# A change to a kernel

A Trainium2 kernel in raw Bass. Each change is traced through the code before it is run; then its result is given, and at the end why.

## The inputs

From the reference program:

~~~python
kernel_name = 'mk_gnn_resnorm_d4_gnn_r16_9bc49c'
~~~

The reference program's inputs, by name, type and shape:

~~~text
x: float32 [3125, 128]
src: int32 [50000]
dst: int32 [50000]
edge_attr_128: float32 [50000, 128]
edge_weight: float32 [50000]
L0_gnn_W1: float32 [128, 128]
L0_gnn_b1: float32 [128]
L0_gnn_W2: float32 [128, 128]
L0_gnn_b2: float32 [128]
L0_gnn_W3: float32 [128, 128]
L0_gnn_b3: float32 [128]
L1_gnn_weight_l: float32 [128, 128]
L1_gnn_weight_r: float32 [128, 128]
L1_gnn_att: float32 [1, 4, 32]
L1_gnn_bias: float32 [128]
L2_gnn_W_f: float32 [384, 128]
L2_gnn_b_f: float32 [128]
L2_gnn_W_s: float32 [384, 128]
L2_gnn_b_s: float32 [128]
L3_gnn_conv_W: float32 [10, 128, 128]
L3_gnn_conv_b: float32 [10, 128]
L3_gnn_ln_g: float32 [10, 128]
L3_gnn_ln_b: float32 [10, 128]
L3_gnn_res_W: float32 [128, 128]
L3_gnn_res_b: float32 [128]
L3_gnn_res_g: float32 [128]
L3_gnn_res_beta: float32 [128]
~~~

## The kernel

This version passes the check below. Parts that the changes do not touch are left out, as marked.

~~~python
import numpy as np
import concourse.bass as bass
from concourse import mybir
F32 = mybir.dt.float32
I32 = mybir.dt.int32
BF16 = mybir.dt.bfloat16
ALU = mybir.AluOpType
ACT = mybir.ActivationFunctionType
AX = mybir.AxisListType
N = 3125
E = 50000
D = 128
T = 125
NS = N // T
G = 6
NG = -(-N // G)
EB = 512
PARTS = 3
# ... lines 19 to 25 left out
class Order:
    def __init__(self, eng, sem):
        self.eng, self.sem, self.n, self.base = eng, sem, 0, 0
# ... lines 29 to 32 left out
class Semaphores:
    def __init__(self, nc):
        self.nc, self.taken, self.c, self.stages = nc, [], {}, 0
    def take(self, name):
        self.taken.append(self.nc.alloc_semaphore(name))
        return self.taken[-1]
# ... lines 39 to 47 left out
def dram_scratch(nc):
    return {
# ... lines 50 to 54 left out
        "breaks": nc.dram_tensor("segment_break_rows", [4, KP, 128], BF16).ap(),
        "p_src": nc.dram_tensor("gate_source_rows", [N, 2 * D], F32).ap(),
    }
def constants(nc, c):
    s_c = c["sems"].take("constants_step")
# ... lines 60 to 80 left out
BW = 450
GB = BW // G
NSP = -(-N // BW)
# ... lines 84 to 91 left out
def edge_lanes(nc, c, d, x_src, x_dst, x_w, x, columns):
    from contextlib import ExitStack
    with ExitStack() as ctx:
        def sb(name, shape, dt=F32):
            return ctx.enter_context(nc.sbuf_tensor(name, shape, dt))
        def pb(name, shape, dt=F32):
            return ctx.enter_context(nc.psum_tensor(name, shape, dt))
# ... lines 99 to 150 left out
         s_lt, s_tab, s_p, s_lx, s_xt, s_xc) = (c["sems"].take("lanes_" + n) for n in names)
        s_row = [c["sems"].take(f"search_row_gathered_{k}") for k in range(GC)]
        s_gl = [c["sems"].take(f"lanes_gathered_{k}") for k in range(GC)]
        s_fix = c["sems"].take("lanes_made_local")
# ... lines 155 to 225 left out
                t = nc.tensor.transpose(p_t[:, s // 4 % GC, s % 4, 0:T], xn[:, s, :], c["ident"][0:T, 0:T])
# ... lines 227 to 246 left out
                    m = nc.tensor.transpose(p_t[:, k, w, :], lanes[:, k, :, w], c["ident"][:, :])
# ... lines 248 to 311 left out
def build_adjacency(nc, c, d, stage, ly):
    from contextlib import ExitStack
    with ExitStack() as ctx:
        def sb(name, shape, dt=F32):
            return ctx.enter_context(nc.sbuf_tensor(name, shape, dt))
# ... lines 317 to 342 left out
         s_af, s_ao, s_d, s_v, s_in, s_rt, s_n, s_t, s_c) = (c["sems"].take("build_" + n) for n in names)
        s_st = c["adj_stored"]
# ... lines 345 to 524 left out
    def sb(name, shape, dt=F32):
        return nc.alloc_sbuf_tensor(name, shape, dt)
    return {
        "sems": Semaphores(nc),
# ... lines 529 to 534 left out
        "x_t": sb("x_t", [128, N]), "h_t": sb("h_t", [128, N]),
    }
CW = 500
# ... lines 538 to 541 left out
HEADS, HF = 4, 32
SLOPE = 0.2
LOG_EXP = "natural_log_exp_and_others"
def scope(nc, stack):
    def sb(name, shape, dt=F32):
        return stack.enter_context(nc.sbuf_tensor(name, shape, dt))
# ... lines 548 to 559 left out
KC = KP // 4
OUTSIDE = 4000
class EdgePath:
    def __init__(self, nc, c, d, ctx, x_src, x_dst, room):
        sb, pb = scope(nc, ctx)
# ... lines 565 to 572 left out
        self.after = sb("pairs_up_to_tile", [NS - 1, 1])
        self.unit, self.shift = (room[:, NS * D + k * KP:NS * D + (k + 1) * KP] for k in range(2))
        self.passed = room[0:NS - 1, NS * D + 2 * KP:NS * D + 3 * KP]
        self.work = sb("path_work", [128, 16 * 128])
# ... lines 577 to 583 left out
        self.ps = pb("path_psum", [128, 3, 512])
# ... lines 585 to 589 left out
            c["sems"].take("path_" + n) for n in names)
# ... lines 591 to 598 left out
    def stores(self, act, n):
# ... lines 600 to 625 left out
    def tensor(self, pe, n):
        nc, c, ps = self.nc, self.c, self.ps
        turned = ps[0:KC, 1:3, :].rearrange("k w (a e) -> k w a e", a=4)
# ... lines 629 to 661 left out
                    m = nc.tensor.transpose(turned[:, w, a, :], self.differs[:, w, a * KC:(a + 1) * KC], c["ident"][:, :])
# ... lines 663 to 668 left out
                    m = nc.tensor.matmul(turned[0:1, w, a, 0:KC], self.breaks[:, 2 + w, a, e:e + 1], c["ident"][0:KC, 0:KC], start=True, stop=True)
            m.then_inc(self.s_pt, 1)
    def vector(self, dve, n):
        c, ps, vec, breaks = self.c, self.ps, self.nc.vector, self.breaks
        turned = ps[0:KC, 1:3, :].rearrange("k w (a e) -> k w a e", a=4)
# ... lines 674 to 695 left out
        if n == 6:
            dve.wait_ge(self.s_pd, 1)
            vec.tensor_tensor(c["pair_dst"][:, :], ps[:, 2, 0:KP], self.shift[:, :], ALU.subtract).then_inc(self.s_dl, 1)
            dve.wait_ge(self.s_pr, 1)
            vec.tensor_copy(c["pair_src"][:, :], ps[:, 0, 0:KP]).then_inc(self.s_dl, 1)
        if n == 8:
            dve.wait_ge(self.s_tr, 1)
            vec.tensor_copy(self.dstt[:, :, :].rearrange("k a e -> k (a e)"), ps[0:KC, 1, :]).then_inc(self.s_tc, 1)
            dve.wait_ge(self.s_nb, 1)
            for w, k in enumerate((2, 0)):
                vec.tensor_tensor(self.differs[:, w, :], ps[:, k, 0:KP], c["pair_dst"][:, :], ALU.not_equal).then_inc(self.s_bm, 1)
        if n == 10:
            dve.wait_ge(self.s_bt, 1)
            vec.tensor_scalar(breaks[:, 0:2, :, :].rearrange("k w a e -> k w (a e)"), ps[0:KC, 1:3, :], NEG, None, ALU.mult).then_inc(self.s_bs, 1)
# ... lines 710 to 712 left out
                vec.tensor_tensor_scan(breaks[:, 3, a, ::-1], breaks[:, 1, a, ::-1], breaks[:, 1, a, ::-1], 0.0, ALU.min, ALU.min).then_inc(self.s_ba, 1)
            dve.wait_ge(self.s_ba, 8)
            vec.tensor_copy(self.broken[:, :, :, :], breaks[:, :, :, :]).then_inc(self.s_bc, 1)
        if n == 12:
            dve.wait_ge(self.s_pt, 1)
            vec.tensor_copy(c["lane_passes"][0:1, :, :].rearrange("o w (a k) -> o w a k", a=4), turned[0:1, :, :, 0:KC])
SPANS = [(k, min(BW, N - k)) for k in range(0, N, BW)]
# ... lines 720 to 727 stand in the diff
    def __init__(self, nc, c, ctx, tag, weights, vectors, norm, ring=None):
        sb, _ = scope(nc, ctx)
        self.c, self.tag, self.norm, self.weights, self.vectors = c, tag, norm, weights, vectors
        self.held = 0 if ring is None else HELD
        self.L = L = len(weights)
        self.nv = len(vectors)
        self.w = sb(tag + "_weights", [128, L, D])
        self.rows = sb(tag + "_vector_rows", [self.nv * L, D])
        self.ring = ring
        self.loads = 16 * (L + sum(len(v) for v in vectors))
        self.s_first = []
        if ring is not None:
            self.take_weights()
            self.take()
    def take_weights(self):
        self.s_w = self.c["sems"].take(self.tag + "_weights_loaded")
    def take(self):
        self.s_a = [self.c["sems"].take(f"{self.tag}_adjacency_loaded_{k}") for k in range(2)]
    def make_ring(self, nc, ctx):
        sb, _ = scope(nc, ctx)
        self.ring = sb(self.tag + "_adjacency", [128, 2, NS, BW])
        self.take()
        self.s_first = [self.c["sems"].take(f"{self.tag}_first_adjacency_loaded_{k}") for k in range(FIRST_PARTS)]
# ... lines 751 to 753 left out
    def load_layer(self, eng, l):
        eng.dma_start(self.w[:, l, :], self.weights[l]).then_inc(self.s_w, 16)
        for r, v in enumerate(self.vectors):
            eng.dma_start(self.rows[r * self.L + l:r * self.L + l + 1, :], v[l].unsqueeze(0)).then_inc(self.s_w, 16)
# ... lines 758 to 760 left out
    def begin_ring(self, eng, d):
        for k, sem in enumerate(self.s_first):
            part = slice(k * NS // FIRST_PARTS, (k + 1) * NS // FIRST_PARTS)
            eng.dma_start(self.ring[:, 0, part, :], d["adj"][0][:, part, :]).then_inc(sem, 16)
        self.load(eng, d, 1)
    def wait_loaded(self, pe, n, s):
        if n == 0 and self.s_first:
            if s * FIRST_PARTS % NS == 0:
                pe.wait_ge(self.s_first[s * FIRST_PARTS // NS], 16)
# ... lines 770 to 779 stand in the diff
        (self.s_t, self.s_c, self.s_sq, self.s_vr, self.s_ln, self.s_dv, self.s_o, self.s_e) = (c["sems"].take(f"{tag}_{n}") for n in (
            "sum_ready", "centred", "squares_ready", "variance_ready", "log_ready", "deviation_ready", "out", "eps_ready"))
    def use(self, center, variance):
        self.center, self.variance = center, variance
    def tensor_center(self, pe, j):
        n = SPANS[j][1]
        pe.wait_ge(self.s_t, j + 1)
        if j >= 1:
            pe.wait_ge(self.s_o, j)
        self.nc.tensor.matmul(self.center[:, 0:n], self.c["center_w"][:, :], self.t[:, j % 2, 0:n], start=True, stop=True).then_inc(self.s_c, 1)
    def tensor_variance(self, pe, j):
        n = SPANS[j][1]
        pe.wait_ge(self.s_sq, j + 1)
        self.nc.tensor.matmul(self.variance[:, 0:n], self.c["mean_w"][:, :], self.sq[:, 0:n], start=True, stop=True).then_inc(self.s_vr, 1)
    def scalar(self, act, j):
        n = SPANS[j][1]
        sq = self.sq[:, 0:n]
        self.nc.scalar.preload_act_table_set(LOG_EXP)
        act.wait_ge(self.s_e, 1)
        act.wait_ge(self.s_c, j + 1)
        if j >= 1:
            act.wait_ge(self.s_o, j)
        self.nc.scalar.activation(sq, self.center[:, 0:n], ACT.Square).then_inc(self.s_sq, 1)
        act.wait_ge(self.s_vr, j + 1)
        self.nc.scalar.activation(sq, self.variance[:, 0:n], ACT.Ln, bias=self.eps[:, 0:1]).then_inc(self.s_ln, 1)
        act.wait_ge(self.s_ln, j + 1)
        self.nc.scalar.activation(sq, sq, ACT.Exp, scale=-0.5).then_inc(self.s_dv, 1)
    def vector(self, dve, j):
        c0, n = SPANS[j]
        if j == 0:
            self.nc.vector.memset(self.eps[:, :], EPS).then_inc(self.s_e, 1)
        self.nc.vector.tensor_tensor(self.t[:, j % 2, 0:n], self.other[:, c0:c0 + n], self.c["h_t"][:, c0:c0 + n], ALU.add).then_inc(self.s_t, 1)
        dve.wait_ge(self.s_dv, j + 1)
        self.nc.vector.tensor_tensor(self.c["x_t"][:, c0:c0 + n], self.center[:, 0:n], self.sq[:, 0:n], ALU.mult).then_inc(self.s_o, 1)
class NormHead:
    def __init__(self, nc, c, tag):
        self.nc, self.c = nc, c
        (self.s_t, self.s_c, self.s_sq, self.s_vr, self.s_ln, self.s_dv, self.s_o) = (c["sems"].take(f"{tag}_{n}") for n in (
            "sum_ready", "centred", "squares_ready", "variance_ready", "log_ready", "deviation_ready", "out"))
    def use(self, t, sq, center, variance, eps):
        self.t, self.sq, self.center, self.variance, self.eps = t, sq, center, variance, eps
    def tensor_center(self, pe, j):
        n = SPANS[j][1]
        pe.wait_ge(self.s_t, j + 1)
        if j >= 2:
            pe.wait_ge(self.s_o, j - 1)
        self.nc.tensor.matmul(self.center[j % 2][:, 0:n], self.c["center_w"][:, :], self.t[:, j % 2, 0:n], start=True, stop=True).then_inc(self.s_c, 1)
    def tensor_variance(self, pe, j):
        n = SPANS[j][1]
        pe.wait_ge(self.s_sq, j + 1)
        if j >= 2:
            pe.wait_ge(self.s_ln, j - 1)
        self.nc.tensor.matmul(self.variance[j % 2][:, 0:n], self.c["mean_w"][:, :], self.sq[j % 2][:, 0:n], start=True, stop=True).then_inc(self.s_vr, 1)
    def scalar_squares(self, act, j):
        n = SPANS[j][1]
        act.wait_ge(self.s_c, j + 1)
        if j >= 2:
            act.wait_ge(self.s_o, j - 1)
        self.nc.scalar.activation(self.sq[j % 2][:, 0:n], self.center[j % 2][:, 0:n], ACT.Square).then_inc(self.s_sq, 1)
    def scalar_deviation(self, act, j):
        sq = self.sq[j % 2][:, 0:SPANS[j][1]]
        act.wait_ge(self.s_vr, j + 1)
        self.nc.scalar.activation(sq, self.variance[j % 2][:, 0:SPANS[j][1]], ACT.Ln, bias=self.eps[:, 0:1]).then_inc(self.s_ln, 1)
        act.wait_ge(self.s_ln, j + 1)
        self.nc.scalar.activation(sq, sq, ACT.Exp, scale=-0.5).then_inc(self.s_dv, 1)
    def vector_sum(self, dve, j):
        c0, n = SPANS[j]
        if j >= 2:
            dve.wait_ge(self.s_c, j - 1)
        self.nc.vector.scalar_tensor_tensor(self.t[:, j % 2, 0:n], self.c["x_t"][:, c0:c0 + n], 2.0, self.c["h_t"][:, c0:c0 + n], ALU.mult, ALU.add).then_inc(self.s_t, 1)
    def vector_out(self, dve, j):
# ... lines 851 to 882 stand in the diff
class TablesTail:
    def __init__(self, nc, c, d, ctx, norm, weights, rows, room, path):
        sb, _ = scope(nc, ctx)
        self.nc, self.c, self.norm, self.weights, self.rows, self.table = nc, c, norm, weights, rows, d["h_r"]
        self.w = sb("gat_weights", [128, 2 * D])
        self.rest = path.work[0:T, 3 * BW:3 * BW + WIDE * D].rearrange("r (t f) -> r t f", t=WIDE)
        self.out = path.floats[0:T, :, :, :]
        self.room = room[0:T, 0:NS * D].rearrange("r (s f) -> r s f", s=NS)
        self.s_w, self.s_m, self.s_p, self.s_r, self.s_c = (c["sems"].take("gat_" + n) for n in (
            "weights_loaded", "tiles_multiplied", "parts_ready", "rest_ready", "sources_copied"))
        self.s_st = [c["sems"].take(f"gat_sources_stored_{k}") for k in range(2)]
    def use(self, ps):
        self.target, self.source = ps[0:T, 0, :, :], ps[0:T, 1, :, :]
    def load(self, eng):
        for k, w in enumerate(self.weights):
            eng.dma_start(self.w[:, k * D:(k + 1) * D], w).then_inc(self.s_w, 16)
    def tensor(self, pe, j):
        if j == 0:
            pe.wait_ge(self.s_w, 32)
        else:
            pe.wait_ge(self.s_r, 2 * j - 1)
        pe.wait_ge(self.norm.s_o, j + 1)
        for t, ps in enumerate((self.target, self.source)):
            for k, s in enumerate(READY[j]):
                i = self.nc.tensor.matmul(ps[:, k, :], self.c["x_t"][:, s * T:(s + 1) * T], self.w[:, t * D:(t + 1) * D], start=True, stop=True)
            i.then_inc(self.s_m, 1)
    def scalar(self, act, j):
        s0, n = READY[j][0], len(READY[j])
        act.wait_ge(self.s_m, 2 * j + 1)
        self.nc.scalar.copy(self.rows[:, 0, s0:s0 + n, :], self.target[:, 0:n, :]).then_inc(self.s_p, 1)
        for p in (1, 2):
            act.wait_ge(self.s_r, 2 * j + p)
            self.nc.scalar.copy(self.rows[:, p, s0:s0 + n, :], self.rest[:, 0:n, :]).then_inc(self.s_p, 1)
    def vector(self, dve, j):
        s0, n = READY[j][0], len(READY[j])
        dve.wait_ge(self.s_m, 2 * j + 2)
        if j >= 2:
            dve.wait_ge(self.s_st[j % 2], j // 2 * 16)
        self.nc.vector.tensor_copy(self.out[:, j % 2, 0:n, :], self.source[:, 0:n, :]).then_inc(self.s_c, 1)
        dve.wait_ge(self.s_p, 3 * j + 1)
        self.nc.vector.tensor_tensor(self.rest[:, 0:n, :], self.target[:, 0:n, :], self.rows[:, 0, s0:s0 + n, :], ALU.subtract).then_inc(self.s_r, 1)
        dve.wait_ge(self.s_p, 3 * j + 2)
        self.nc.vector.tensor_tensor(self.rest[:, 0:n, :], self.rest[:, 0:n, :], self.rows[:, 1, s0:s0 + n, :], ALU.subtract).then_inc(self.s_r, 1)
    def store(self, sp, j):
        s0, n = READY[j][0], len(READY[j])
        sp.wait_ge(self.s_c, j + 1)
        sp.dma_start(self.table[s0 * T:(s0 + n) * T, :].rearrange("(s r) f -> r s f", r=T), self.out[:, j % 2, 0:n, :]).then_inc(self.s_st[j % 2], 16)
    def stored(self, sp):
        for k in range(2):
            sp.wait_ge(self.s_st[k], 16 * len(range(k, NSP, 2)))
class Residual:
    FROM, EVERY = 8, 3
    def __init__(self, nc, c, ctx, l):
        sb, pb = scope(nc, ctx)
        self.nc, self.c, self.l = nc, c, l
        self.sum = sb("identity_branch", [128, N])
        self.sq = sb("identity_squares", [128, BW])
        self.normed = sb("identity_normed", [128, BW])
        self.ps = pb("identity_psum", [128, 512])
        (self.s_y, self.s_sq, self.s_vr, self.s_ln, self.s_dv, self.s_nm, self.s_o, self.s_x) = (c["sems"].take("identity_" + n) for n in (
            "multiplied", "squares_ready", "variance_ready", "log_ready", "deviation_ready", "normed", "out", "added"))
    def use(self, w, vecs, eps, variance, L, nv):
        self.w, self.eps, self.variance = w, eps, variance
        self.row = [vecs[:, r * L + self.l:r * L + self.l + 1] for r in range(nv)]
# ... lines 947 to 949 left out
    def tensor_multiply(self, pe, n):
        k = self.at(n)
        if k is not None:
            c0, cols = SPANS[k]
            if k >= 1:
                pe.wait_ge(self.s_nm, k)
            self.nc.tensor.matmul(self.ps[:, 0:cols], self.w[:, self.l, :], self.c["x_t"][:, c0:c0 + cols], start=True, stop=True).then_inc(self.s_y, 1)
    def tensor_variance(self, pe, n):
        k = self.at(n)
        if k is not None:
            cols = SPANS[k][1]
            pe.wait_ge(self.s_sq, k + 1)
            self.nc.tensor.matmul(self.variance[:, 0:cols], self.c["mean_w"][:, :], self.sq[:, 0:cols], start=True, stop=True).then_inc(self.s_vr, 1)
# ... lines 963 to 970 left out
    def scalar_deviation(self, act, n):
        k = self.at(n)
        if k is not None:
            sq = self.sq[:, 0:SPANS[k][1]]
            act.wait_ge(self.s_vr, k + 1)
            self.nc.scalar.activation(sq, self.variance[:, 0:SPANS[k][1]], ACT.Ln, bias=self.eps[:, 0:1]).then_inc(self.s_ln, 1)
            act.wait_ge(self.s_ln, k + 1)
            self.nc.scalar.activation(sq, sq, ACT.Exp, scale=-0.5).then_inc(self.s_dv, 1)
    def scalar_gelu(self, act, n):
        k = self.at(n)
        if k is not None:
            c0, cols = SPANS[k]
            act.wait_ge(self.s_nm, k + 1)
            self.nc.scalar.activation(self.sum[:, c0:c0 + cols], self.normed[:, 0:cols], ACT.Gelu, bias=self.row[2], scale=self.row[1]).then_inc(self.s_o, 1)
    def vector(self, dve, n):
        k = self.at(n)
        if k is not None:
            cols = SPANS[k][1]
            dve.wait_ge(self.s_dv, k + 1)
            if k >= 1:
                dve.wait_ge(self.s_o, k)
            self.nc.vector.scalar_tensor_tensor(self.normed[:, 0:cols], self.ps[:, 0:cols], self.row[0], self.sq[:, 0:cols], ALU.add, ALU.mult).then_inc(self.s_nm, 1)
    def pool(self, pool):
        for k, (c0, cols) in enumerate(SPANS):
            pool.wait_ge(self.s_o, k + 1)
            self.nc.gpsimd.tensor_tensor(self.sum[:, c0:c0 + cols], self.sum[:, c0:c0 + cols], self.c["x_t"][:, c0:c0 + cols], ALU.add).then_inc(self.s_x, 1)
def gcn_layers(nc, c, d, ly, tail, path=None, branch=None, nodes=None, tables=None, head=None):
    from contextlib import ExitStack
    L, tag, norm, w, ring, nv = ly.L, ly.tag, ly.norm, ly.w, ly.ring, ly.nv
    depth = L if branch is None else L - 1
    with ExitStack() as ctx:
        sb, pb = scope(nc, ctx)
        CM, BIAS = BW, 64
        vecs = sb(tag + "_vectors", [128, nv * L])
        h = [sb(tag + "_scaled_nodes", [T, NS, D]), sb(tag + "_scaled_nodes_odd", [T, NS, D]) if tables is None else tables.room]
        y = sb(tag + "_aggregate", [128, 2, CM])
        eps = sb(tag + "_eps", [128, 1])
        hp = pb(tag + "_node_psum", [128, 2, WIDE, D])
        op = pb(tag + "_out_psum", [128, 2, 512])
        vp = pb(tag + "_vector_psum", [128, 512])
        if norm:
            yb = sb(tag + "_normed", [128, CM])
            wm = sb(tag + "_weight_means", [128, 2, L])
            sq = sb(tag + "_squares", [128, CM])
            mp = pb(tag + "_moments", [128, 2, 512])
        names = ("nodes_multiplied", "nodes_scaled", "block_summed", "block_read", "centring_step", "vectors_turned", "bias_mean_ready",
                 "vectors_ready", "squares_ready", "variance_ready", "deviation_ready", "block_normed", "log_ready", "block_out", "eps_ready")
        (s_hm, s_hs, s_bs, s_br, s_cs, s_vt, s_bm, s_vec, s_sq, s_vr, s_dv, s_nm, s_ln, s_out, s_e) = (
            c["sems"].take(f"{tag}_{n}") for n in names)
        blocks = [(l, b, SPANS[b][0], SPANS[b][1]) for l in range(depth) for b in range(NSP)]
# ... lines 1021 to 1029 stand in the diff
        block = ctx.enter_context(nc.Block())
        @block.sync
        def _(sp):
            if tables is not None:
                sp.wait_ge(c["dinv_stored"], 16)
                sp.dma_start(c["dinv_b"][:, :], d["dinv"].unsqueeze(0).to_broadcast([128, N])).then_inc(c["dinv_loaded"], 16)
                tables.load(sp)
            if ly.held:
                for k in range(2):
                    sp.wait_ge(c["adj_stored"][k], 16 * len(range(1 - k, NSP, 2)))
            if head is not None:
                ly.begin_ring(sp, d)
            for n in range(2, len(blocks)):
                sp.wait_ge(s_bs, n - 1)
                ly.load(sp, d, n)
                if tables is not None and n >= ended + 4:
                    tables.store(sp, n - ended - 4)
            if tables is not None:
                for j in range(len(blocks) - ended - 4, NSP):
                    tables.store(sp, j)
                tables.stored(sp)
            if nodes is not None:
                nodes.sync(sp)
        @block.gpsimd
        def _(pool):
            if path is not None:
                path.pool(pool)
            if branch is not None:
                branch.pool(pool)
        @block.tensor
        def _(pe):
            if head is None:
                pe.wait_ge(ly.s_w, ly.loads)
            else:
                head.tensor_center(pe, 0)
                head.tensor_center(pe, 1)
            nc.tensor.transpose(vp[:, 0:nv * L], ly.rows[:, :], c["ident"][0:nv * L, 0:nv * L]).then_inc(s_vt, 1)
            if norm:
                head.tensor_variance(pe, 0)
                pe.wait_ge(s_cs, 4)
                nc.tensor.matmul(vp[:, BIAS:BIAS + L], c["mean_w"][:, :], vecs[:, 0:L], start=True, stop=True).then_inc(s_bm, 1)
# ... lines 1071 to 1081 left out
            def variance(n):
                cols = blocks[n][3]
                pe.wait_ge(s_sq, n + 1)
                nc.tensor.matmul(mp[:, 1, 0:cols], c["mean_w"][:, :], sq[:, 0:cols], start=True, stop=True).then_inc(s_vr, 1)
            if head is not None:
                head.tensor_variance(pe, 1)
                head.tensor_center(pe, 2)
                pe.wait_ge(head.s_o, 1)
            multiply(0, 0)
            if head is not None:
                head.tensor_variance(pe, 2)
                head.tensor_center(pe, 3)
                pe.wait_ge(head.s_o, 2)
            multiply(0, 1)
            for n, (l, b, _, cols) in enumerate(blocks):
                if n >= 2:
                    pe.wait_ge(s_br, n - 1)
                for s in range(NS):
                    if b == 0:
                        for k in range(NSP):
                            if s == READY[k][0]:
                                pe.wait_ge(s_hs, l * NSP + k + 1)
                                if l == 0 and k + 2 < NSP:
                                    if head is not None:
                                        if k + 3 < NSP:
                                            head.tensor_variance(pe, k + 3)
                                        if k + 4 < NSP:
                                            head.tensor_center(pe, k + 4)
                                        pe.wait_ge(head.s_o, k + 3)
                                    multiply(0, k + 2)
                    ly.wait_loaded(pe, n, s)
                    m = nc.tensor.matmul(op[:, n % 2, 0:cols], h[l % 2][:, s, :], ring[0:T, n % 2, s, 0:cols],
                                         start=s == 0, stop=s == NS - 1)
                    if branch is not None and s == BRANCH_AT:
                        branch.tensor_multiply(pe, n)
                    if norm and n >= 1 and s == VAR_AT:
# ... lines 1118 to 1131 stand in the diff
                if path is not None:
# ... lines 1133 to 1143 stand in the diff
        @block.scalar
        def _(act):
            if path is not None:
                path.loads(act)
            act.wait_ge(s_e, 1)
            if head is not None:
                nc.scalar.preload_act_table_set(LOG_EXP)
                head.scalar_squares(act, 0)
                head.scalar_squares(act, 1)
                head.scalar_deviation(act, 0)
                head.scalar_deviation(act, 1)
                for j in range(2, NSP):
                    head.scalar_squares(act, j)
                    head.scalar_deviation(act, j)
            act.wait_ge(s_vec, 1)
            for n, (l, b, c0, cols) in enumerate(blocks):
                row = [vecs[:, r * L + l:r * L + l + 1] for r in range(nv)]
                yk = y[:, n % 2, 0:cols]
                if not norm:
                    act.wait_ge(s_br, n + 1)
                    nc.scalar.activation(c["h_t"][:, c0:c0 + cols], yk, ACT.Relu, bias=row[0]).then_inc(s_out, 1)
                    path.stores(act, n)
                    if n >= ended:
                        tail.scalar(act, n - ended)
                        tables.scalar(act, n - ended)
                    continue
                nc.scalar.preload_act_table_set(LOG_EXP)
                act.wait_ge(s_br, n + 1)
# ... lines 1172 to 1177 stand in the diff
                nc.scalar.activation(sq[:, 0:cols], sq[:, 0:cols], ACT.Exp, scale=-0.5).then_inc(s_dv, 1)
# ... lines 1179 to 1186 stand in the diff
            vec.memset(eps[:, :], EPS).then_inc(s_e, 1)
            if head is None:
                dve.wait_ge(ly.s_w, ly.loads)
            else:
                head.vector_sum(dve, 0)
                head.vector_sum(dve, 1)
            if norm:
                vec.tensor_reduce(wm[:, 0, :], w[:, :, :], AX.X, ALU.add).then_inc(s_cs, 1)
# ... lines 1195 to 1197 left out
                vec.tensor_tensor(w[:, :, :], w[:, :, :], wm[:, 1, :].unsqueeze(2).to_broadcast([128, L, D]), ALU.subtract).then_inc(s_cs, 1)
                dve.wait_ge(s_vt, 1)
                vec.tensor_copy(vecs[:, :], vp[:, 0:nv * L]).then_inc(s_cs, 1)
            else:
                dve.wait_ge(s_vt, 1)
                vec.tensor_copy(vecs[:, :], vp[:, 0:nv * L]).then_inc(s_vec, 1)
            def scale(l, b):
                m = l * NSP + b
                s0, k = READY[b][0], len(READY[b])
                dve.wait_ge(s_hm, m + 1)
                vec.tensor_tensor(h[l % 2][:, s0:s0 + k, :], hp[0:T, m % 2, 0:k, :],
                                  c["dinv_n"][:, s0:s0 + k].unsqueeze(2).to_broadcast([T, k, D]), ALU.mult).then_inc(s_hs, 1)
            for b in range(NSP):
                if head is not None:
                    if b == 0:
# ... lines 1213 to 1215 left out
                        vec.tensor_tensor(vecs[:, 0:L], vecs[:, 0:L], vp[:, BIAS:BIAS + L], ALU.subtract).then_inc(s_vec, 1)
                        dve.wait_ge(s_vec, 1)
                    if b + 1 < NSP:
                        head.vector_out(dve, b + 1)
                    if b + 3 < NSP:
                        head.vector_sum(dve, b + 3)
                scale(0, b)
            if ly.held:
                dve.wait_ge(c["dinv_loaded"], 16)
            for n, (l, b, c0, cols) in enumerate(blocks):
                if n >= 1 and blocks[n - 1][0] + 1 < depth:
                    scale(blocks[n - 1][0] + 1, blocks[n - 1][1])
                dve.wait_ge(s_bs, n + 1)
                yk = y[:, n % 2, 0:cols]
                if not norm and n >= 2:
                    dve.wait_ge(s_out, n - 1)
                vec.tensor_tensor(yk, op[:, n % 2, 0:cols], c["dinv_b"][:, c0:c0 + cols], ALU.mult).then_inc(s_br, 1)
                if path is not None:
# ... lines 1234 to 1241 stand in the diff
                        dve.wait_ge(s_out, n)
                    vec.scalar_tensor_tensor(yb[:, 0:cols], yk, vecs[:, l:l + 1], sq[:, 0:cols], ALU.add, ALU.mult).then_inc(s_nm, 1)
                if n >= ended:
# ... lines 1245 to 1256 stand in the diff
NSB = KP // SB
PER_SB = SB // PQ
BEHIND = PER_SB + 6
BRIDGE_AT = 30
HOLD = BEHIND + 6
def attention(nc, c, d, att, rows, acc, meanwhile):
    from contextlib import ExitStack
    with ExitStack() as ctx:
        sb, pb = scope(nc, ctx)
        HW = HF + 1
        SW = HEADS * HW
        L = PQ * 128
# ... lines 1269 to 1297 left out
        scale = sb("carried_scale", [T, HEADS])
# ... lines 1299 to 1310 left out
         s_fl, s_dp, s_c, s_cc, s_hf, s_tp, s_d, s_k, s_kk, s_sl, s_x, s_w, s_wc, s_msg, s_A, s_rs, s_O) = (c["sems"].take("att_" + n) for n in names)
        s_g = [c["sems"].take(f"att_sources_gathered_{k}") for k in range(HOLD)]
        s_dr = [c["sems"].take(f"att_node_rows_loaded_{k}") for k in range(4)]
        s_bk = [c["sems"].take(f"att_breaks_loaded_{k}") for k in range(3)]
# ... lines 1315 to 1367 left out
                    nc.tensor.matmul(o, xj[:, b % HOLD, q, :], c["ident"][:, :], start=True, stop=False, is_transpose=True)
# ... lines 1369 to 1385 left out
                nc.tensor.transpose(p_T, sc_e[:, :], c["ident"][:, :]).then_inc(s_T, 1)
            def turn_ends(s):
                pe.wait_ge(s_lt, s + 1)
                nc.tensor.matmul(p_r[:, 0:NL], lane_top[:, 127:128], c["ident"][0:NL, 0:NL], start=True, stop=True)
                nc.tensor.matmul(p_r[:, NL:2 * NL], lane_top[:, 0:1], c["ident"][0:NL, 0:NL], start=True, stop=True).then_inc(s_r, 1)
# ... lines 1391 to 1402 left out
                nc.tensor.transpose(p_w[:, 0:NL], wt[:, :], c["ident"][0:NL, 0:NL]).then_inc(s_w, 1)
# ... lines 1404 to 1606 left out
class Bridge:
    def __init__(self, nc, c, ctx):
        sb, _ = scope(nc, ctx)
        self.w = sb("gate_node_weights", [128, 2, 2 * D])
        self.bias = sb("gate_bias", [T, 2 * D])
        self.att_bias = sb("attention_bias", [128, 1])
        self.s_w, self.s_n = (c["sems"].take("bridge_" + n) for n in ("weights_loaded", "weights_negated"))
# ... lines 1614 to 1622 left out
GROUPS = [(s, min(4, NS - s)) for s in range(0, NS, 4)]
def bridge(nc, c, d, br, acc, rows):
    from contextlib import ExitStack
    with ExitStack() as ctx:
        sb, pb = scope(nc, ctx)
# ... lines 1628 to 1632 left out
        sq = sb("norm1_squares", [128, 2, CW])
        eps = sb("norm1_eps", [128, 1])
# ... lines 1635 to 1642 left out
        (s_e, s_sm, s_sg, s_si, s_y, s_tt, s_t, s_c, s_sq, s_vr, s_ln, s_dv, s_o, s_mt, s_ms, s_f, s_sc) = (c["sems"].take("bridge_" + n) for n in names)
        s_p = [c["sems"].take(f"bridge_part_{k}_ready") for k in range(PARTS)]
        s_r = [c["sems"].take(f"bridge_rest_{k}_ready") for k in range(PARTS - 1)]
        s_st = [c["sems"].take(f"bridge_sources_stored_{k}") for k in range(2)]
        block = ctx.enter_context(nc.Block())
        def there(g):
            return 0 <= g < NG_
# ... lines 1650 to 1657 left out
        def _(pe):
            def turn(g):
                s0, n = GROUPS[g]
# ... lines 1661 to 1664 left out
                    m = nc.tensor.transpose(p_t[:, k, 0:T], y[:, g % 2, k, :], c["ident"][0:T, 0:T])
# ... lines 1666 to 1678 left out
            def multiply(g):
                s0, n = GROUPS[g]
# ... lines 1681 to 1685 left out
                        m = nc.tensor.matmul(p_m[:, 1 - w, k, :], c["x_t"][:, (s0 + k) * T:(s0 + k + 1) * T], br.w[:, 1 - w, :], start=True, stop=True)
# ... lines 1687 to 1698 left out
        def _(act):
# ... lines 1700 to 1718 left out
            def part(p, g):
                s0, n = GROUPS[g]
# ... lines 1721 to 1736 left out
        def _(dve):
            vec = nc.vector
            vec.memset(eps[:, :], EPS).then_inc(s_e, 1)
            def normed(g):
                s0, n = GROUPS[g]
# ... lines 1742 to 1752 left out
            def added(g):
                s0, n = GROUPS[g]
# ... lines 1755 to 1759 left out
            def scaled(g):
                s0, n = GROUPS[g]
                dve.wait_ge(s_dv, g + 1)
                vec.tensor_tensor(c["x_t"][:, s0 * T:(s0 + n) * T], p_c[:, g % 2, 0:n * T], sq[:, g % 2, 0:n * T], ALU.mult).then_inc(s_o, 1)
# ... lines 1764 to 1769 left out
            def rest(p, g):
                s0, n = GROUPS[g]
# ... lines 1772 to 1793 left out
        sb, pb = scope(nc, ctx)
# ... lines 1795 to 1814 left out
        (s_w, s_wn, s_cl, s_oh, s_oht, s_eT, s_et, s_z, s_zr, s_ab, s_ex, s_ln, s_sp, s_gt, s_msg, s_A, s_O, s_fin) = (
            c["sems"].take("gate_" + n) for n in names)
        s_g = [c["sems"].take(f"gate_sources_gathered_{k}") for k in range(4)]
        s_e = [c["sems"].take(f"gate_edges_loaded_{k}") for k in range(4)]
        s_dr = [c["sems"].take(f"gate_node_rows_loaded_{k}") for k in range(4)]
# ... lines 1820 to 1858 left out
                    m = nc.tensor.transpose(p_e[:, b % 2, q * 128:(q + 1) * 128], e_n[:, b % 4, q, :], c["ident"][:, :])
# ... lines 1860 to 1966 left out
                        vec.tensor_tensor(c["h_t"][:, cols], c["h_t"][:, cols], odd[:, cols], ALU.add).then_inc(s_fin, 1)
# ... lines 1968 to 1985 left out
def graph_network(nc, a, out):
    from contextlib import ExitStack
    c = shared_tensors(nc)
    c["sems"].begin(c)
    d = dram_scratch(nc)
    constants(nc, c)
    c["adj_stored"] = [c["sems"].take(f"adjacency_columns_stored_{k}") for k in range(2)]
    c["dinv_loaded"], c["dinv_stored"] = c["sems"].take("dinv_loaded"), c["sems"].take("dinv_stored")
    L = a["L3_gnn_conv_W"].shape[0]
    deep = {n: [a["L3_gnn_" + n][l] for l in range(L)] for n in ("conv_W", "conv_b", "ln_g", "ln_b")}
    layers, middle = ExitStack(), ExitStack()
    lz = Layers(nc, c, layers, "deep", deep["conv_W"] + [a["L3_gnn_res_W"]], [deep["conv_b"] + [a["L3_gnn_res_b"]], deep["ln_g"] + [a["L3_gnn_res_g"]],
                                                                              deep["ln_b"] + [a["L3_gnn_res_beta"]]], True)
    near = middle.enter_context(nc.sbuf_tensor("near_room", [128, PARTS * NS * D // 2], F32))
    rows = near[0:T, :].bitcast(BF16).rearrange("r (p s f) -> r p s f", p=PARTS, s=NS)
    with ExitStack() as held:
        sb, _ = scope(nc, held)
# ... lines 2003 to 2019 left out
        norm = NormTail(nc, c, held, "norm0", c["x_t"], path.work)
        gcn_layers(nc, c, d, ly, norm, path=path, tables=TablesTail(nc, c, d, held, norm, (a["L1_gnn_weight_l"], a["L1_gnn_weight_r"]), rows, near, path))
    c["sems"].end()
    wf, ws = a["L2_gnn_W_f"], a["L2_gnn_W_s"]
    with middle:
        sb, _ = scope(nc, middle)
# ... lines 2026 to 2028 left out
        attention(nc, c, d, a["L1_gnn_att"], rows, acc,
                  lambda sp: br.load(sp, nc, wf, ws, a["L2_gnn_b_f"], a["L2_gnn_b_s"], a["L1_gnn_bias"]))
        target = sb("gate_target_rows", [T, PARTS, NS, 2 * D], BF16)
        bridge(nc, c, d, br, acc, target)
        c["sems"].end()
        lz.take_weights()
        gated_conv(nc, c, d, a["edge_attr_128"], wf, ws, target, lz, (near, wide))
    c["sems"].end()
# ... lines 2037 to 2044 stand in the diff
def kernel(**inputs):
    import numpy as _np
    import concourse.bacc as _bacc
    from concourse import mybir as _mybir
    from concourse.bass_utils import run_bass_kernel_spmd as _run
    nc = _bacc.Bacc("TRN2", target_bir_lowering=False, num_devices=1)
    arrays, args = {}, {}
    for name in _INS:
        a = _np.ascontiguousarray(inputs[name])
        if name == 'edge_attr_128':
            rows = _np.zeros((E + EB, D), a.dtype)
            rows[:E] = a
            a = rows
# ... lines 2058 to 2063 left out
~~~

## The check

Each version is built for the chip and then run in the instruction-level simulator with its race detector on. The run must end, and the outputs must be finite and agree with the reference within bounds. A version can fail by a data race, a semaphore race, a deadlock, NaN or inf, wrong values, a read of memory that it has not written, or a refusal by the build. The simulator fills memory that was never written with NaN and refuses most reads of bytes that still belong to an earlier tile.

## Change 1, to the kernel above

~~~diff
--- before.py
+++ after.py
@@ -720,8 +720,8 @@
 READY = [[s for s in range(NS) if k < (s + 1) * T <= k + n] for k, n in SPANS]
 WIDE = max(len(r) for r in READY)
 DONE = [(NU - 1 + (k + n - 1) // T) // PQ for k, n in SPANS]
-VAR_AT, MUL_AT, BRANCH_AT, BRANCH_VAR_AT, NODES_AT = 8, 17, 2, 13, 4
-TAIL_AT = {False: (4, 8), True: (19, 23)}
+VAR_AT, MUL_AT, BRANCH_AT, BRANCH_VAR_AT, NODES_AT = 8, 17, 2, 13, 18
+TAIL_AT = (4, 8)
 FIRST_PARTS = 5
 TABLES_AT = 19
 class Layers:
@@ -770,10 +770,9 @@
         elif s == 0 and n >= self.held:
             pe.wait_ge(self.s_a[n % 2], (n // 2 + (n % 2 if self.s_first else 0)) * 16)
 class NormTail:
-    def __init__(self, nc, c, ctx, tag, other, work=None):
+    def __init__(self, nc, c, ctx, tag, other, work):
         sb, _ = scope(nc, ctx)
         self.nc, self.c, self.other = nc, c, other
-        work = sb(tag + "_work", [128, 3 * BW]) if work is None else work
         self.t = work[:, 0:2 * BW].rearrange("p (k c) -> p k c", k=2)
         self.sq = work[:, 2 * BW:3 * BW]
         self.eps = sb(tag + "_eps", [128, 1])
@@ -851,32 +850,67 @@
         c0, n = SPANS[j]
         dve.wait_ge(self.s_dv, j + 1)
         self.nc.vector.tensor_tensor(self.c["x_t"][:, c0:c0 + n], self.center[j % 2][:, 0:n], self.sq[j % 2][:, 0:n], ALU.mult).then_inc(self.s_o, 1)
-class NodesOut:
-    def __init__(self, nc, c, ctx, norm, out):
+class NodesNorm:
+    def __init__(self, nc, c, ctx, other, out):
         sb, _ = scope(nc, ctx)
-        self.nc, self.c, self.norm, self.out = nc, c, norm, out
+        self.nc, self.c, self.other, self.out = nc, c, other, out
+        self.t = sb("norm_work", [128, 2, BW])
         self.rows = sb("out_nodes", [T, 2, WIDE, D])
-        self.s_t, self.s_c = (c["sems"].take("out_" + n) for n in ("tiles_turned", "tiles_copied"))
+        self.sq = sb("out_squares", [T, WIDE, D])
+        self.total = sb("out_feature_sum", [T, 2, WIDE])
+        self.spread = sb("out_square_sum", [T, 2, WIDE])
+        self.scale = sb("out_deviation", [T, 2, WIDE])
+        (self.s_t, self.s_tt, self.s_m, self.s_c, self.s_sq, self.s_v, self.s_ln, self.s_dv, self.s_o) = (c["sems"].take(f"out_{n}") for n in (
+            "sum_ready", "tiles_turned", "features_summed", "tiles_centred", "squares_ready", "squares_summed", "log_ready", "deviation_ready", "tiles_scaled"))
         self.s_st = [c["sems"].take(f"out_stored_{k}") for k in range(2)]
-    def use(self, turned):
-        self.turned = turned
+    def use(self, turned, eps):
+        self.turned, self.eps = turned, eps
+    def there(self, j):
+        return 0 <= j < NSP
+    def tiles(self, j):
+        k = len(READY[j])
+        return self.rows[:, j % 2, 0:k, :], self.turned[j % 2][0:T, 0:k * D].rearrange("r (s f) -> r s f", f=D), k
     def tensor(self, pe, j):
-        pe.wait_ge(self.norm.s_o, j + 1)
+        pe.wait_ge(self.s_t, j + 1)
+        if j >= 2:
+            pe.wait_ge(self.s_c, j - 1)
+        for k, s in enumerate(READY[j]):
+            i = self.nc.tensor.transpose(self.turned[j % 2][0:T, k * D:(k + 1) * D], self.c["x_t"][:, s * T:(s + 1) * T], self.c["ident"][:, :])
+        i.then_inc(self.s_tt, 1)
+    def scalar(self, act, j):
+        rows, _, k = self.tiles(j)
+        act.wait_ge(self.s_c, j + 1)
         if j >= 1:
-            pe.wait_ge(self.s_c, j)
-        for k, s in enumerate(READY[j]):
-            i = self.nc.tensor.transpose(self.turned[0:T, k * D:(k + 1) * D], self.c["x_t"][:, s * T:(s + 1) * T], self.c["ident"][:, :])
-        i.then_inc(self.s_t, 1)
+            act.wait_ge(self.s_v, j)
+        self.nc.scalar.activation(self.sq[:, 0:k, :], rows, ACT.Square).then_inc(self.s_sq, 1)
+        act.wait_ge(self.s_v, j + 1)
+        if j >= 2:
+            act.wait_ge(self.s_o, j - 1)
+        self.nc.scalar.activation(self.scale[:, j % 2, 0:k], self.spread[:, j % 2, 0:k], ACT.Ln, bias=self.eps[0:T, 0:1], scale=1.0 / D).then_inc(self.s_ln, 1)
+        act.wait_ge(self.s_ln, j + 1)
+        self.nc.scalar.activation(self.scale[:, j % 2, 0:k], self.scale[:, j % 2, 0:k], ACT.Exp, scale=-0.5).then_inc(self.s_dv, 1)
+    def vector_sum(self, dve, j):
+        c0, n = SPANS[j]
+        self.nc.vector.tensor_tensor(self.c["x_t"][:, c0:c0 + n], self.other[:, c0:c0 + n], self.c["h_t"][:, c0:c0 + n], ALU.add).then_inc(self.s_t, 1)
     def vector(self, dve, j):
-        k = len(READY[j])
-        dve.wait_ge(self.s_t, j + 1)
+        rows, turned, k = self.tiles(j)
+        vec = self.nc.vector
+        dve.wait_ge(self.s_tt, j + 1)
+        vec.tensor_reduce(self.total[:, j % 2, 0:k], turned, AX.X, ALU.add).then_inc(self.s_m, 1)
+        dve.wait_ge(self.s_m, j + 1)
         if j >= 2:
             dve.wait_ge(self.s_st[j % 2], j // 2 * 16)
-        self.nc.vector.tensor_copy(self.rows[:, j % 2, 0:k, :].rearrange("r s f -> r (s f)"), self.turned[0:T, 0:k * D]).then_inc(self.s_c, 1)
+        vec.scalar_tensor_tensor(rows, self.total[:, j % 2, 0:k].unsqueeze(2).to_broadcast([T, k, D]), -1.0 / D, turned, ALU.mult, ALU.add).then_inc(self.s_c, 1)
+        dve.wait_ge(self.s_sq, j + 1)
+        if j >= 2:
+            dve.wait_ge(self.s_ln, j - 1)
+        vec.tensor_reduce(self.spread[:, j % 2, 0:k], self.sq[:, 0:k, :], AX.X, ALU.add).then_inc(self.s_v, 1)
+        dve.wait_ge(self.s_dv, j + 1)
+        vec.tensor_tensor(rows, rows, self.scale[:, j % 2, 0:k].unsqueeze(2).to_broadcast([T, k, D]), ALU.mult).then_inc(self.s_o, 1)
     def sync(self, sp):
         for j in range(NSP):
             s0, k = READY[j][0], len(READY[j])
-            sp.wait_ge(self.s_c, j + 1)
+            sp.wait_ge(self.s_o, j + 1)
             sp.dma_start(self.out[s0 * T:(s0 + k) * T, :].rearrange("(s r) f -> r s f", r=T), self.rows[:, j % 2, 0:k, :]).then_inc(self.s_st[j % 2], 16)
         for k in range(2):
             sp.wait_ge(self.s_st[k], 16 * len(range(k, NSP, 2)))
@@ -1021,9 +1055,8 @@
         ended = (depth - 1) * NSP
         if branch is not None:
             branch.use(w, vecs, eps, mp[:, 0, :], L, nv)
-            tail.use(branch.ps, mp[:, 0, :])
-            nodes.use(vp)
-            head.use(tail.t, (branch.sq, branch.normed), (branch.ps, op[:, 1, :]), (mp[:, 0, :], mp[:, 1, :]), eps)
+            nodes.use((vp, branch.ps), eps)
+            head.use(nodes.t, (branch.sq, branch.normed), (branch.ps, op[:, 1, :]), (mp[:, 0, :], mp[:, 1, :]), eps)
         else:
             tail.use(path.ps[:, 0, :], path.ps[:, 1, :])
             tables.use(hp)
@@ -1118,14 +1151,14 @@
                         variance(n - 1)
                     if branch is not None and s == BRANCH_VAR_AT:
                         branch.tensor_variance(pe, n)
-                    if n > ended and s == TAIL_AT[norm][0]:
+                    if tail is not None and n > ended and s == TAIL_AT[0]:
                         tail.tensor_center(pe, n - ended - 1)
-                    if n > ended and s == TAIL_AT[norm][1]:
+                    if tail is not None and n > ended and s == TAIL_AT[1]:
                         tail.tensor_variance(pe, n - ended - 1)
                     if tables is not None and n > ended and s == TABLES_AT:
                         tables.tensor(pe, n - ended - 1)
-                    if nodes is not None and n > ended + 1 and s == NODES_AT:
-                        nodes.tensor(pe, n - ended - 2)
+                    if nodes is not None and n > ended and s == NODES_AT:
+                        nodes.tensor(pe, n - ended - 1)
                     if n >= 1 and s == MUL_AT and blocks[n - 1][0] + 1 < depth:
                         multiply(blocks[n - 1][0] + 1, blocks[n - 1][1])
                 m.then_inc(s_bs, 1)
@@ -1133,11 +1166,9 @@
                     path.tensor(pe, n)
             if norm:
                 variance(len(blocks) - 1)
-            if nodes is not None:
-                nodes.tensor(pe, NSP - 2)
-            tail.tensor_center(pe, NSP - 1)
-            tail.tensor_variance(pe, NSP - 1)
             if tables is not None:
+                tail.tensor_center(pe, NSP - 1)
+                tail.tensor_variance(pe, NSP - 1)
                 tables.tensor(pe, NSP - 1)
             if nodes is not None:
                 nodes.tensor(pe, NSP - 1)
@@ -1172,6 +1203,8 @@
                 nc.scalar.activation(sq[:, 0:cols], yk, ACT.Square, bias=row[0]).then_inc(s_sq, 1)
                 branch.scalar_squares(act, n)
                 branch.scalar_deviation(act, n)
+                if n > ended:
+                    nodes.scalar(act, n - ended - 1)
                 act.wait_ge(s_vr, n + 1)
                 nc.scalar.activation(sq[:, 0:cols], mp[:, 1, 0:cols], ACT.Ln, bias=eps[:, 0:1]).then_inc(s_ln, 1)
                 act.wait_ge(s_ln, n + 1)
@@ -1179,8 +1212,9 @@
                 act.wait_ge(s_nm, n + 1)
                 nc.scalar.activation(c["h_t"][:, c0:c0 + cols], yb[:, 0:cols], ACT.Gelu, bias=row[2], scale=row[1]).then_inc(s_out, 1)
                 branch.scalar_gelu(act, n)
-                if n >= ended:
-                    tail.scalar(act, n - ended)
+            if nodes is not None:
+                nc.scalar.preload_act_table_set(LOG_EXP)
+                nodes.scalar(act, NSP - 1)
         @block.vector
         def _(dve):
             vec = nc.vector
@@ -1234,8 +1268,8 @@
                     path.vector(dve, n)
                 if branch is not None:
                     branch.vector(dve, n)
-                if nodes is not None and n > ended + 1:
-                    nodes.vector(dve, n - ended - 2)
+                if nodes is not None and n > ended:
+                    nodes.vector(dve, n - ended - 1)
                 if norm:
                     dve.wait_ge(s_dv, n + 1)
                     if n >= 1:
@@ -1245,12 +1279,13 @@
                     if n == ended and branch is not None:
                         dve.wait_ge(branch.s_x, NSP)
                     dve.wait_ge(s_out, n + 1)
-                    tail.vector(dve, n - ended)
                     if tables is not None:
+                        tail.vector(dve, n - ended)
                         tables.vector(dve, n - ended)
+                    if nodes is not None:
+                        nodes.vector_sum(dve, n - ended)
             if nodes is not None:
-                for j in (NSP - 2, NSP - 1):
-                    nodes.vector(dve, j)
+                nodes.vector(dve, NSP - 1)
 def four(nc, eng, table, b, top):
     return nc.values_load_multi_w_load_instructions(table[0:1, b * PQ:(b + 1) * PQ], engines=(eng.engine,), min_val=0, max_val=top)[1]
 SB = 16
@@ -2037,8 +2072,7 @@
     with layers as ctx:
         lz.make_ring(nc, ctx)
         branch = Residual(nc, c, ctx, L)
-        tail = NormTail(nc, c, ctx, "norm3", branch.sum)
-        gcn_layers(nc, c, d, lz, tail, branch=branch, nodes=NodesOut(nc, c, ctx, tail, out), head=NormHead(nc, c, "norm2"))
+        gcn_layers(nc, c, d, lz, None, branch=branch, nodes=NodesNorm(nc, c, ctx, branch.sum, out), head=NormHead(nc, c, "norm2"))
 _INS = ['x', 'src', 'dst', 'edge_attr_128', 'edge_weight', 'L0_gnn_W1', 'L0_gnn_b1', 'L0_gnn_W2', 'L0_gnn_b2', 'L0_gnn_W3', 'L0_gnn_b3',
         'L1_gnn_weight_l', 'L1_gnn_weight_r', 'L1_gnn_att', 'L1_gnn_bias', 'L2_gnn_W_f', 'L2_gnn_b_f', 'L2_gnn_W_s', 'L2_gnn_b_s',
         'L3_gnn_conv_W', 'L3_gnn_conv_b', 'L3_gnn_ln_g', 'L3_gnn_ln_b', 'L3_gnn_res_W', 'L3_gnn_res_b', 'L3_gnn_res_g', 'L3_gnn_res_beta']
~~~

### Trace

1. Hunks in order.
- Constants: `NODES_AT` 4 to 18, `TAIL_AT` becomes one pair.
- `NormTail`: `work` is required and its own allocation goes.
- `NodesOut` becomes `NodesNorm`: SBUF `norm_work`, `out_nodes`, `out_squares`, `out_feature_sum`, `out_square_sum`, `out_deviation`; nine semaphores plus `s_st[0..1]`; the store waits on `s_o`.
- `use`: `turned` is `(vp, branch.ps)`, and `head` takes `nodes.t`.
- PE: tail calls guarded; `nodes.tensor(n-ended-1)` at s = 18 for n > ended; epilogue keeps `nodes.tensor(NSP-1)`.
- ACT: `nodes.scalar(n-ended-1)` before the `s_vr` wait; `tail.scalar` removed; an epilogue call for the last j.
- DVE: `nodes.vector(n-ended-1)` before the `s_dv` wait; `nodes.vector_sum(n-ended)` after the `s_out` wait; one epilogue call.
- Call site: `tail` is None. `block.sync` is not touched.

2. Numbers. NSP = 7. READY is tiles 0-2, 3-6, 7-9, 10-13, 14-17, 18-20, 21-24, so k is 3 or 4 and WIDE = 4. Write e for `ended`; the last layer's blocks are e to e+6, and `len(blocks)` = e+7.

3. Space and names. Removed: 5400 bytes of `norm3_work` and a small eps. Added: 3600 + 2048 + 3·32 = 5744 bytes; `out_nodes` stays at 4096. Growth is about 344 bytes and the full total cannot be formed from the printed lines. The tuple has nine names against nine strings. PSUM allocations do not change: hp 2, op 2, vp 1, mp 2, branch.ps 1, which is eight banks.

4. Is `norm_work` right for the head? `head.use(nodes.t, ...)` indexes `self.t[:, j % 2, 0:n]` in a [128, 2, 450] tile. The shape matches, and `vector_sum` of the head writes it before `tensor_center` reads it under `s_t`.

5. Operands. A transpose of [128, 125] writes [125, 128] into `turned[...][0:T, k*D:(k+1)*D]`; four of them fill 512 fp32 columns, one bank. `scalar_tensor_tensor` takes `total` from SBUF and `turned` from PSUM, a single PSUM tensor input, which the Trainium skill's PSUM page allows to VectorE. The arithmetic is turned - total/D, then squares summed, then exp(-0.5·ln(spread/D + eps)): a layer norm along features, without affine terms, as the removed tail did.

6. Do `vp` and `branch.ps` have other users in the last layer? `vp` is used for the vector rows and bias mean at the start, read by DVE before its later increments. `branch.ps` is read by DVE under `s_nm`, then gelu under `s_o`, then Pool under `s_x`. DVE waits `branch.s_x, NSP` at n == e before `vector_sum(0)`, and `nodes.tensor` waits `s_t`. Those lines also put every old reader of `x_t` in front of the in-place sum into `x_t`. Reuse by j ≥ 2 waits `s_c, j - 1`, whose increment follows both DVE reads of that bank.

7. ACT and DVE handshake for middle j = 2, at n = e+3. DVE: reduce to `s_m`, centred rows to `s_c`, then wait `s_sq` 3. ACT has `s_br` e+4 from the aggregate copy at the top of the same DVE iteration, issues its own Square (outer `s_sq`), then `nodes.scalar(2)`: waits `s_c` 3, gives Square, waits `s_v` 3, Ln, Exp. DVE takes `s_sq` 3, gives `s_v`, waits `s_dv` 3, gives `s_o` 3. Within these two engines nothing is circular, provided DVE gets as far as `s_c`.

8. What stands ahead of `s_c` on DVE? For j ≥ 2: `dve.wait_ge(self.s_st[j % 2], j // 2 * 16)`. With j = 2 this is `s_st[0]` ≥ 16, which only the store of j = 0 increments. SP issues that in `nodes.sync(sp)`, which comes after its whole loop `for n in range(2, len(blocks)): sp.wait_ge(s_bs, n - 1)`. The last trip is n = e+6 and waits for `s_bs` ≥ e+5, meaning blocks 0 to e+4 have all finished on PE. Does PE finish block e+4 while DVE stands at this wait in iteration n = e+3?

9. PE in block e+4. Entry: `s_br` ≥ e+3, given by DVE by iteration e+2. At s = 8: `variance(e+3)` waits `s_sq` ≥ e+4, which ACT gives in its iteration e+3 before `nodes.scalar(2)`; available. At s = 18: `nodes.tensor(pe, 3)` waits `s_t` ≥ 4. The fourth increment of `s_t` is `vector_sum(3)`, issued by DVE in iteration n = e+3, after that iteration's `nodes.vector(2)`. `m.then_inc(s_bs, 1)` of block e+4 comes after s = 24, so it cannot be reached.

10. Closing the circle: DVE at iteration e+3 waits on `s_st[0]` from store 0; SP has not issued store 0 because it waits for `s_bs` e+5; PE cannot give that because it waits for `s_t` 4; DVE would give `s_t` 4 only after its `s_st[0]` wait. Three queues, each in program order, with no alternative incrementer in the printed code.

11. Would the earlier form have had the same circle? There `nodes.vector(2)` stood at n = e+4, after DVE waited `s_bs` ≥ e+5, the very count SP needs. PE's block e+4 needed only sums up to DVE iteration e+3. So the store wait was harmless. Moving the node stage one block earlier consumed exactly that distance, and NODES_AT = 18 is still inside the block.

12. Could an earlier trip stop first? j = 0 and 1 have no `s_st` wait. PE block e+1 waits `s_t` 1 from DVE iteration e; block e+2 waits `s_t` 2 from iteration e+1; block e+3 waits `s_t` 3 from iteration e+2. All are reachable, and SP needs only `s_bs` for its ring loads. The bodies of `ly.load` and `at` are left out; neither can move `nodes.sync` ahead of SP's loop.

13. Weighing. The buffers, banks, operands and arithmetic hold on the printed lines. The cycle through `s_st[0]`, `s_bs` and `s_t` does not depend on timing and comes before any store to the output. The forecast is a deadlock in the last layer, at DVE iteration e+3, with PE stuck in block e+4.

Verdict before the run: it deadlocks (chance of passing: 3 in 100).

### Result

The version deadlocked.

~~~text
DeadlockException: Deadlock detected!
simulate(): machine quiescent with 6 timeline(s) still parked — deadlock:
  Core 0: SP waits for PE, PE waits for DVE, DVE waits for SP.
  The program has branches, so an instruction said to be still to come may never run.
  Core 0: SP is stuck at I-66263 (DMACopy, kernel.py:753): deep_block_summed (Sem136) is 67 and must be >= 68. PE I-68816 (Matmult, kernel.py:1146) would add 1, but comes 10 instructions after I-68806, where PE is stuck; 2 more instructions would add to it.
  Core 0: PE is stuck at I-68806 (EventSemaphore, just before kernel.py:878): out_sum_ready (Sem116) is 3 and must be >= 4. DVE I-70259 (TensorTensor, kernel.py:894) would add 1, but comes 6 instructions after I-70249, where DVE is stuck; 3 more instructions would add to it.
  Core 0: DVE is stuck at I-70249 (TensorScalarPtr, kernel.py:903): out_stored_0 (Sem125) is 0 and must be >= 16. SP I-66265 (DMACopy, kernel.py:914) would add 16, but comes 1 instruction after I-66263, where SP is stuck; 3 more instructions would add to it.
  Core 0: ACT is stuck at I-69619 (EventSemaphore, just before kernel.py:885): out_tiles_centred (Sem119) is 2 and must be >= 3. DVE I-70249 (TensorScalarPtr, kernel.py:903) would add 1, but DVE is stuck at it; 4 more instructions would add to it.
  Core 0: PL is stuck at I-70335 (EventSemaphore, just after kernel.py:1030): barrier_Pool_Activation_PE_DVE_SP_gather (Sem96) is 0 and must be >= 4. DVE I-70330 (Drain, just after kernel.py:909) would add 1, but comes 44 instructions after I-70249, where DVE is stuck; 3 more instructions would add to it.
~~~

## Trying a fix

Step 10 found this ring: SP holds at deep_block_summed 67 of 68, PE at out_sum_ready 3 of 4, DVE at out_stored_0 0 of 16. Store 0 can be issued inside SP's ring loop, keeping the node stage's earlier place and two row slots.

~~~diff
--- before.py
+++ after.py
@@ -908,9 +908,9 @@
         dve.wait_ge(self.s_dv, j + 1)
         vec.tensor_tensor(rows, rows, self.scale[:, j % 2, 0:k].unsqueeze(2).to_broadcast([T, k, D]), ALU.mult).then_inc(self.s_o, 1)
-    def sync(self, sp):
-        for j in range(NSP):
-            s0, k = READY[j][0], len(READY[j])
-            sp.wait_ge(self.s_o, j + 1)
-            sp.dma_start(self.out[s0 * T:(s0 + k) * T, :].rearrange("(s r) f -> r s f", r=T), self.rows[:, j % 2, 0:k, :]).then_inc(self.s_st[j % 2], 16)
+    def store(self, sp, j):
+        s0, k = READY[j][0], len(READY[j])
+        sp.wait_ge(self.s_o, j + 1)
+        sp.dma_start(self.out[s0 * T:(s0 + k) * T, :].rearrange("(s r) f -> r s f", r=T), self.rows[:, j % 2, 0:k, :]).then_inc(self.s_st[j % 2], 16)
+    def stored(self, sp):
         for k in range(2):
             sp.wait_ge(self.s_st[k], 16 * len(range(k, NSP, 2)))
@@ -1078,4 +1078,6 @@
                 if tables is not None and n >= ended + 4:
                     tables.store(sp, n - ended - 4)
+                if nodes is not None and n >= ended + 3:
+                    nodes.store(sp, n - ended - 3)
             if tables is not None:
                 for j in range(len(blocks) - ended - 4, NSP):
@@ -1083,5 +1085,7 @@
                 tables.stored(sp)
             if nodes is not None:
-                nodes.sync(sp)
+                for j in range(len(blocks) - ended - 3, NSP):
+                    nodes.store(sp, j)
+                nodes.stored(sp)
         @block.gpsimd
         def _(pool):
~~~

Store j follows the load of block e+j+3, when blocks to e+j+1 are finished, so DVE can reach `s_o` j+1 without a later load. Stores 0 to 3 go in the loop and 4 to 6 after it, each once and in order. Every `s_st` wait then has its store ahead of the SP wait that closed the ring. No space is added. The remaining risk is a race or a numeric fault in the new norm that the deadlock hid. Chance of passing: 88 in 100.

The patched version passed the check.

The run confirms that the ring is gone and that no race or numeric fault stood behind it; the patched version was not run on a chip. It cures the fault and gives up no overlap: load e+j+4 already needs `vector_sum(j+1)`, which follows `nodes.vector(j)`. "Every `s_st` wait then has its store ahead of the SP wait that closed the ring" is false: stores 3 and 4 come after it, harmlessly.

## Why change 1 failed

The rule comes from the code: a queue cannot pass an unmet wait, so a store that frees a row slot must not stand behind a wait that needs the slot's next user. The distance of one block, which step 11 names, protected these lines before the change. The debugging page of the Trainium skill counts unsatisfiable semaphore waits among hang causes, so a chip would hang too (not run).

The trace in hindsight. The forecast was right and its cause is the reported one. Steps 8 to 10 decided it.

Step 8 is false where it says of `s_st[0]` ≥ 16 "which only the store of j = 0 increments": stores 2, 4 and 6 add to it too, and for the same reason step 10's "no alternative incrementer" is too strong. SP issues all three after store 0, so none of them could open the ring.

Step 6 is false about the readers of one bank: "`branch.ps` is read by DVE under `s_nm`, then gelu under `s_o`, then Pool under `s_x`". Gelu reads `self.normed` and Pool reads `self.sum`; of the three readers named, only DVE reads `branch.ps`. The ordering drawn from it still holds, and the patched version passed with the same banks. The sum that step 6 calls in-place is not: `vector_sum` reads `self.other` and `h_t` and writes `x_t`.

Step 12 leaned on the left-out bodies of `ly.load` and `at`; the result settles that they do not stop an earlier trip. The open space total in step 3 is settled too: the version was built and ran.

To carry over. When a stage that waits for an output store is moved a block earlier, recheck where the store queue issues that store: list every wait ahead of it, and test whether the engines meeting those waits need the moved stage to finish first.
